# A change to a kernel

A Trainium2 kernel in raw Bass for eight cores. Each change is traced through the code before it is run; then its result is given, and at the end why.

## The inputs

From the reference program:

~~~python
kernel_name = 'mk_seq_preln_d1_jaxref_2048_e87a02'
def setup_inputs(seed: int = 0):
    np.random.seed(seed)
    _w = jnp.asarray
    def _L0_attn_setup():
        import jax, jax.numpy as jnp
        import numpy as np
        H, DH, DR = (16, 128, 64)
        DN = DH - DR
        EPS = 1e-06
        def rmsnorm(x, w):
            return x * jax.lax.rsqrt(jnp.mean(x * x, axis=-1, keepdims=True) + EPS) * w
        def apply_rope(x, f):
            B, S, Hh, dr = x.shape
            xp = x.reshape(B, S, Hh, dr // 2, 2)
            x0, x1 = (xp[..., 0], xp[..., 1])
            cos, sin = (f[..., 0], f[..., 1])
            r0 = x0 * cos - x1 * sin
            r1 = x0 * sin + x1 * cos
            return jnp.stack([r0, r1], axis=-1).reshape(B, S, Hh, dr)
        key = jax.random.key(seed)
        ks = jax.random.split(key, 6)
        B, S, D, DL = (2, 2048, 2048, 512)
        x = jax.random.normal(ks[0], (B, S, D), jnp.float32)
        pos = jnp.arange(S, dtype=jnp.float32)[:, None]
        inv = 1.0 / 10000.0 ** (jnp.arange(0, DR, 2, dtype=jnp.float32) / DR)
        theta = pos * inv
        freqs = jnp.stack([jnp.cos(theta), jnp.sin(theta)], axis=-1)
        sc = lambda k, sh: jax.random.normal(k, sh, jnp.float32) * 0.02
        wq_w = sc(ks[1], (H * DH, D))
        wq_b = jnp.zeros((H * DH,), jnp.float32)
        wkv_a_w = sc(ks[2], (DL, D))
        wkv_b_w = sc(ks[3], (2 * H * DH, DL))
        norm_w = jnp.ones((DL,), jnp.float32)
        out_w = sc(ks[4], (D, H * DH))
        out_b = jnp.zeros((D,), jnp.float32)
        return dict(x=x, freqs=freqs, wq_w=wq_w, wq_b=wq_b, wkv_a_w=wkv_a_w, wkv_b_w=wkv_b_w, norm_w=norm_w, out_w=out_w, out_b=out_b)
    _L0_attn_in = _L0_attn_setup()
    def _L0_ffn_setup():
        import jax, jax.numpy as jnp
        import numpy as np
        B, S, H, I = (1, 64, 2048, 6144)
        def _quantized_matmul(x, w, scale):
            wq = w.astype(jnp.float8_e4m3fn).astype(x.dtype)
            y = jnp.einsum('bsi,io->bso', x, wq)
            return y * scale
        key = jax.random.key(seed)
        ks = jax.random.split(key, 7)
        return {'x': jax.random.normal(ks[0], (B, S, H), dtype=jnp.float32), 'gate_w': jax.random.normal(ks[1], (H, I), dtype=jnp.float32) * 0.02, 'up_w': jax.random.normal(ks[2], (H, I), dtype=jnp.float32) * 0.02, 'down_w': jax.random.normal(ks[3], (I, H), dtype=jnp.float32) * 0.02, 'gate_scale': jax.random.uniform(ks[4], (I,), dtype=jnp.float32, minval=0.5, maxval=1.5), 'up_scale': jax.random.uniform(ks[5], (I,), dtype=jnp.float32, minval=0.5, maxval=1.5), 'down_scale': jax.random.uniform(ks[6], (H,), dtype=jnp.float32, minval=0.5, maxval=1.5)}
    _L0_ffn_in = _L0_ffn_setup()
    _d = {
        "L0_attn_x": _L0_attn_in["x"],
        "L0_attn_freqs": _L0_attn_in["freqs"],
        "L0_attn_wq_w": _L0_attn_in["wq_w"],
        "L0_attn_wq_b": _L0_attn_in["wq_b"],
        "L0_attn_wkv_a_w": _L0_attn_in["wkv_a_w"],
        "L0_attn_wkv_b_w": _L0_attn_in["wkv_b_w"],
        "L0_attn_norm_w": _L0_attn_in["norm_w"],
        "L0_attn_out_w": _L0_attn_in["out_w"],
        "L0_attn_out_b": _L0_attn_in["out_b"],
        "L0_ffn_gate_w": _L0_ffn_in["gate_w"],
        "L0_ffn_up_w": _L0_ffn_in["up_w"],
        "L0_ffn_down_w": _L0_ffn_in["down_w"],
        "L0_ffn_gate_scale": _L0_ffn_in["gate_scale"],
        "L0_ffn_up_scale": _L0_ffn_in["up_scale"],
        "L0_ffn_down_scale": _L0_ffn_in["down_scale"],
    }
    _x0 = _d["L0_attn_x"]
    _d["L0_attn_x"] = jax.random.normal(jax.random.fold_in(jax.random.key(seed), 1), (4, 2048, 2048), dtype=_x0.dtype)
    del _x0
    return _d
~~~

## The kernel

This version passes the check below. Parts that the changes do not touch are left out, as marked.

~~~python
import numpy as np
import ml_dtypes
import contextlib
import concourse.bass as bass
import concourse.mybir as mybir
from concourse.bass_utils import run_bass_kernel_spmd
from concourse.alu_op_type import AluOpType as Op
F32 = mybir.dt.float32
BF16 = mybir.dt.bfloat16
FP8 = mybir.dt.float8e4
I32 = mybir.dt.int32
AFT = mybir.ActivationFunctionType
# ... lines 13 to 68 left out
def head_plan(h):
    steps = [[] for _ in range(12)]
    ends = [[] for _ in range(12)]
    def put(s, job, b, lo, n):
        steps[s].append((job, b, lo, n))
        if lo + n == UNITS[job[0]]:
            ends[s].append(job)
    n = h + 1
    at = 0
# ... lines 78 to 95 left out
    if h == 15:
        for s, d, lo, n in ([(s, 0, 2 * s, 2) for s in range(6)] + [(s, 1, 3 * s - 18, 3) for s in range(6, 10)]
                            + [(10, 0, 12, 3), (11, 1, 12, 3)]):
            put(s, ("P", 0, d), 7 - d, lo, n)
# ... lines 100 to 107 left out
KIND_COUNT = {
    "T": lambda n, half: 2 * n + half + 1,
# ... lines 110 to 119 left out
def build_nc():
# ... lines 121 to 142 left out
    A = bass.AP
    place = [16512]
    def at(name, cols, dt, offset):
        return nc.alloc_sbuf_tensor_at(name, [128, cols], dt, offset=offset)
# ... lines 147 to 149 left out
    o_xqt = take(32768)
# ... lines 151 to 154 left out
    o_vb1 = take(16640)
    o_kb = take(8192)
    o_wq = take(12288)
    o_wk = take(2048)
    o_wv = take(8192)
    o_ksq = take(4096)
# ... lines 161 to 163 left out
    o_qb = take(4096)
    o_bc = take(8192)
    o_cf = take(1024)
    o_cb = take(1024)
    o_small = take(2816)
    XQT = at("XQT", 16384, BF16, o_xqt)
    OT = at("OT", 16384, BF16, o_ot)
    LATT = at("LATT", 8192, BF16, o_latt)
    VB = [at("VBa", 8320, BF16, o_vb0), at("VBb", 8320, BF16, o_vb1)]
    KB = [at("KBa", 2048, BF16, o_kb), at("KBb", 2048, BF16, o_kb + 4096)]
    QB = [at("QBa", 1024, BF16, o_qb), at("QBb", 1024, BF16, o_qb + 2048)]
    WQ = [at(f"WQ{i}", 2048, BF16, o_wq + 4096 * i) for i in range(3)]
    WK = [at(f"WK{i}", 512, BF16, o_wk + 1024 * i) for i in range(2)]
    WV = [at(f"WV{i}", 2048, BF16, o_wv + 4096 * i) for i in range(2)]
    KSQ = at("KSQ", 2048, BF16, o_ksq)
    QSQ = at("QSQ", 1024, BF16, o_qsq)
    ON = [at("ONa", 512, BF16, o_on), at("ONb", 512, BF16, o_on + 1024)]
    P = [at(f"P{i}", 1024, BF16, o_p + 2048 * i) for i in range(4)]
    X = [at(f"X{i}", 2048, F32, o_ot + 8192 * i) for i in range(4)]
    XOT = [at("XOTa", 4096, BF16, o_wq + 4096), at("XOTb", 4096, BF16, o_vb0 + 8320)]
    XOTL = at("XOTL", 8192, BF16, o_vb1)
    WKVA = [at(f"WKVA{i}", 2048, BF16, o_wolo + 4096 * i) for i in range(4)]
    WST = [at(f"WST{i}", 2048, F32, (o_vb0, o_vb1)[i // 2] + 8192 * (i % 2)) for i in range(4)]
    LATU = [at("LATUa", 2048, F32, o_wolo + 16384), at("LATUb", 2048, F32, o_bc)]
    LSQ = at("LSQ", 2048, BF16, o_wolo + 24576)
    DIAG = at("DIAG", 512, F32, o_wolo + 28672)
    XH = [at(f"XH{i}", 2048, BF16, o_ksq + 4096 * i) for i in range(4)]
    WO = ([at(f"WO{i}", 2048, BF16, o_wolo + 4096 * i) for i in range(8)]
          + [at(f"WO{8 + i}", 2048, BF16, o_vb0 + 4096 * i) for i in range(4)]
          + [at(f"WO{12 + i}", 2048, BF16, (o_wv, o_wv + 4096, o_wq + 4096, o_wq + 8192)[i]) for i in range(4)])
    RES = [at("RES0", 2048, F32, o_latt), at("RES1", 2048, F32, o_latt + 8192), at("RES2", 2048, F32, o_kb),
           at("RES3", 2048, F32, o_ksq)]
# ... lines 196 to 212 stand in the diff
    SR = [at(f"SR{i}", 2048, BF16, o_vb1 + 8192 + 4096 * i) for i in range(2)]
    T24 = [at(f"T24{i}", 1024, BF16, o_vb1 + (24832 + 2048 * i if i < 4 else 20736 + 2048 * (i - 4))) for i in range(6)]
    T1R = [at(f"T1R{i}", 1024, BF16, o_vb1 + 33024 + 2048 * i) for i in range(2)]
    T3R = [at(f"T3R{i}", 1024, BF16, o_vb1 + 37120 + 2048 * i) for i in range(2)]
    MU = at("MU", 1024, F32, o_vb1 + 41216)
    RB = [at(f"RB{i}", 1024, F32, o_vb1 + 47360 + 4096 * i) for i in range(2)]
    OB = [at(f"OB{i}", 1024, F32, o_vb1 + 63744 + 4096 * i) for i in range(2)]
    OUT4 = [OB[0], OB[1], MU, M5C]
    DSC = [at(f"DSC{i}", 512, F32, o_vb1 + 71936 + 2048 * i) for i in range(2)]
    OUTB = at("OUTB", 2048, F32, o_bc)
    CF = at("CF", 256, F32, o_cf)
    CB = at("CB", 512, BF16, o_cb)
    IDF, WQB, NORMW, GSC, USC = CF[:, 0:128], CF[:, 128:144], CF[:, 144:148], CF[:, 148:196], CF[:, 196:244]
    IDB, ONES, MASK = CB[:, 0:128], CB[:, 128:256], A(CB, 256, [[512, 128], [128, 2], [1, 128]])
    so = [o_small]
    def small(name, cols, dt=F32):
        so[0] += 32 * (-(-cols * 4 // 32))
        return at(name, cols, dt, so[0] - 32 * (-(-cols * 4 // 32)))
    C2s = small("C2s", 16)
    M2s = small("M2s", 128)
    C2Q = small("C2Q", 16)
    WROPE = small("WROPE", 16)
    WQBG = small("WQBG", 16)
    EPSC = small("EPSC", 2)
    BNS = [small("BNSa", 24), small("BNSb", 24)]
    MV = small("MV", 48)
    SD = small("SD", 24)
    RSTD = small("RSTD", 24)
    VE = small("VE", 16)
    SHIFT = small("SHIFT", 16)
    MINUS = small("MINUS", 1)
    HALF = small("HALF", 1)
    NM = small("NM", 2, BF16)
    M2 = small("M2", 1)
    DG = small("DG", 2, BF16)
# ... lines 248 to 257 left out
    PS = es.enter_context(nc.psum_tensor("PS", [128, 4096], F32))
    def bank(i, lo=0, hi=512):
        return PS[:, i * 512 + lo:i * 512 + hi]
# ... lines 261 to 270 left out
    d_turn = [sem("d_turn0"), sem("d_turn1")]
# ... lines 272 to 277 left out
    d_spill = [sem(f"d_spill{i}") for i in range(4)]
# ... lines 279 to 286 left out
    v_xh = sem("v_xh")
# ... lines 288 to 304 left out
    v_tb = sem("v_tb")
    v_s2 = sem("v_s2")
    v_s4 = sem("v_s4")
# ... lines 308 to 313 left out
    g_s1 = sem("g_s1")
    g_s3 = sem("g_s3")
# ... lines 316 to 360 left out
    t_m3 = sem("t_m3")
    t_m4 = sem("t_m4")
    t_m5 = sem("t_m5")
    t_m6 = sem("t_m6")
    t_m7 = sem("t_m7")
# ... lines 366 to 375 left out
    order = [(("T", n, half), 6 + half) for n in range(12) for half in range(2)]
    order += first_plan()
    for h in range(16):
        for st in PLAN[h][0]:
            order += [(job, b) for job, b, lo, _ in st if lo == 0]
# ... lines 381 to 405 left out
        qb, j = (0, s) if s < 4 else (1, s - 4)
# ... lines 407 to 413 left out
    def p_ap(gs, lo, n):
        return A(P[gs % 4], lo, [[1024, 128], [512, 2], [1, n]])
    def out_bank(t, d):
        return (7, 6, 0, 1)[d] if t == 0 else (2 + d) % 4
    def ffn_bank(u, which):
        return ((4, 5, 6, 7), (2, 3, 0, 1))[u % 2]["abcd".index(which)]
    def a_raw(u, row, half):
        lo = 2048 * row + 1024 * half
        return W8[u % 4][:, lo:lo + 1024]
    def s_sum(u, k):
        return WS[u % 2][:, 1024 * (k - 1):1024 * k]
# ... lines 425 to 427 left out
    def raw(k, row, half):
        lo = 2048 * row + 1024 * half
        return RW[k][:, lo:lo + 1024]
    def a_block(k, row, qb):
        return A(FUSE, (8 * k + row) * 1024 + qb * 512, [[49152, 128], [2048, 4], [1, 512]])
    def s_block(t, lo=0):
        return A(t, lo, [[t.shape[1], 128], [512, 4], [1, 512]])
# ... lines 435 to 437 left out
    OUT_ORDER = ((1, 1), (0, 0), (0, 1), (1, 0))
    OUT_BANK = (None, BA, BB, BC)
    def out_place(dram, n, t0=0, nt=4):
        g, i = divmod(n, 4)
        qb, half = OUT_ORDER[i]
        return A(dram, (qb * 4 + t0) * 128 * 2048 + half * 1024 + g * 256, [[2048, 128], [128 * 2048, nt], [1, 256]])
    def four_tiles(t, lo=0, nt=4):
        return A(t, lo, [[1024, 128], [256, nt], [1, 256]])
    def bank_tiles(b, nt=4):
        return A(PS, b * 512, [[4096, 128], [256, nt], [1, 256]])
    def scale_of(n, nt=4):
        g, i = divmod(n, 4)
        return A(DSC[g % 2], OUT_ORDER[i][1] * 256, [[512, 128], [0, nt], [1, 256]])
    def sync_prog(e):
# ... lines 452 to 456 left out
        def turn_late(n):
            e.wait_ge(*normalised(n))
            e.dma_start_transpose(out=A(XOTL, (n - 12) * 128, [[8192, 128], [512, 16], [1, 128]]),
# ... lines 460 to 462 left out
        for half in range(2):
            e.dma_start(out=X[0][:, half * 1024:(half + 1) * 1024],
                        in_=xq_d.ap()[0:128, half * 1024:(half + 1) * 1024]).then_inc(d_first[half], 16)
# ... lines 466 to 493 left out
        e.dma_start(out=OUTB[:, :], in_=A(outb_d, 0, [[0, 128], [1, 2048]])).then_inc(d_outb, 16)
        def load_res(t):
            e.dma_start(out=RES[t % 4][:, :], in_=xq_d.ap()[t * 128:(t + 1) * 128, :]).then_inc(d_r[t % 4], 16)
        def turn_heads(h, qb):
            e.wait_ge(v_on, 4 * h + 2 * qb + 2)
            e.dma_start_transpose(out=A(OT, h * 1024 + qb * 512, [[16384, 128], [128, 4], [1, 128]]),
# ... lines 500 to 512 left out
        for qb in range(2):
            e.wait_ge(d_heads[qb], 256)
        load_res(3)
        for t in range(8):
            e.wait_ge(v_add, 4 * (t + 1))
            e.dma_start(out=res_d.ap()[t * 128:(t + 1) * 128, :], in_=RES[t % 4][:, :]).then_inc(d_spill[t % 4], 16)
            e.wait_ge(v_xh, 16 - len(NORM_ON_ACT) + t + 1)
            e.dma_start_transpose(out=A(X2T, t * 128, [[16384, 128], [1024, 16], [1, 128]]),
                                  in_=XH2[t % 2][:, :]).then_inc(d_turn[t % 2], 16)
            if t < 4:
                e.wait_ge(d_spill[t % 4], 16)
                load_res(t + 4)
        for i in range(4):
            e.wait_ge(d_spill[i], 32)
        e.wait_ge(t_m3, 48)
        e.wait_ge(v_fuse, 96)
        def load_scale(g):
            e.dma_start(out=A(DSC[g % 2], 0, [[512, 128], [256, 2], [1, 256]]),
                        in_=A(dsc_d, g * 256, [[0, 128], [1024, 2], [1, 256]])).then_inc(d_dsc[g % 2], 16)
# ... lines 532 to 550 left out
    def gpsimd_prog(e):
        def rstd(n):
            e.wait_ge(v_var, n + 1)
            e.tensor_tensor(VE[:, n:n + 1], MV[:, 2 * n + 1:2 * n + 2], EPSC[:, 0:1], Op.add).then_inc(g_ve, 1)
            e.wait_ge(g_ve, n + 1)
            e.tensor_tensor(RSTD[:, n:n + 1], VE[:, n:n + 1], HALF[:, 0:1], Op.pow).then_inc(g_rstd, 1)
            if n in NORM_ON_ACT:
                e.tensor_tensor(SHIFT[:, n:n + 1], MV[:, 2 * n:2 * n + 1], MINUS[:, 0:1], Op.mult).then_inc(g_minus, 1)
                e.wait_ge(g_rstd, n + 1)
                e.wait_ge(g_minus, normalised(n)[1])
                e.tensor_tensor(SHIFT[:, n:n + 1], SHIFT[:, n:n + 1], RSTD[:, n:n + 1], Op.mult).then_inc(g_shift, 1)
# ... lines 562 to 568 left out
        def load_wo(c0, c1):
            for c in range(c0, c1):
# ... lines 571 to 573 left out
        def first_sums(u):
            e.wait_ge(d_gu[u % 4], 16 * (u // 4 + 1))
            if u >= 2:
                e.wait_ge(t_m5, u - 1)
                e.wait_ge(v_s2, u - 1)
            e.tensor_tensor(s_sum(u, 1), a_raw(u, 1, 0), a_raw(u, 1, 1), Op.add).then_inc(g_s1, 1)
            if u >= 2:
                e.wait_ge(t_m7, u - 1)
            e.tensor_tensor(s_sum(u, 3), a_raw(u, 0, 0), a_raw(u, 1, 0), Op.subtract).then_inc(g_s3, 1)
        def load_top(g, k):
            e.dma_start(out=RW[k][:, 0:2048], in_=dn_d.ap()[g, :, k * 4096:k * 4096 + 2048]).then_inc(d_rp[k], 16)
        def load_low(g, k):
            e.dma_start(out=RW[k][:, 2048:4096],
# ... lines 587 to 598 left out
        rstd(8)
        rstd(9)
        rstd(10)
        rstd(11)
        rstd(12)
        rstd(13)
        rstd(14)
        rstd(15)
        for h in range(1, 16):
            if h == 1:
                e.wait_ge(t_lat, 12)
            elif h >= 3:
                e.wait_ge(t_q, count(("Q", h - 3, 1)))
            e.dma_start(out=WQ[h % 3][:, :], in_=wq_d.ap()[h, :, :]).then_inc(d_wq[h % 3], 16)
            if h >= 2:
                e.wait_ge(t_k, count(("K", h - 2, 3)))
            e.dma_start(out=WK[h % 2][:, :], in_=wk_d.ap()[h, :, :]).then_inc(d_wk[h % 2], 16)
            if h in (1, 3, 7):
                g = (0, 1, 3, 7).index(h)
                if g >= 2:
                    e.wait_ge(t_v, count(("V", g - 2, 15)))
                e.dma_start(out=WV[g % 2][:, :], in_=wv_d.ap()[g, :, :]).then_inc(d_wv[g % 2], 16)
            if 4 <= h < 8:
                load_wo(2 * (h - 4), 2 * (h - 4) + 2)
        e.wait_ge(t_v, count(("V", 3, 15)))
        for c in range(8, 16):
            if c >= 14:
                e.wait_ge(t_q, count(("Q", c - 1, 1)))
            e.wait_ge(t_av, 144 + 3 * (c - 8))
            load_wo(c, c + 1)
        e.wait_ge(t_av, 192)
        for u in range(2):
# ... lines 631 to 642 stand in the diff
            e.wait_ge(v_s4, u - 1)
            if u < 46:
                load_unit(u + 2)
            else:
                load_top(0, u - 46)
                load_low(0, u - 46)
        e.wait_ge(t_m4, 47)
        e.wait_ge(v_s4, 47)
# ... lines 651 to 662 stand in the diff
            for k in range(6):
                i = 6 * g + k + 1
                e.wait_ge(t_e1, i)
                e.wait_ge(v_e1, i)
                e.wait_ge(v_e3, i)
                load_top(g + 1, k)
            for k in range(6):
                i = 6 * g + k + 1
                e.wait_ge(t_e2, i)
                e.wait_ge(t_e3, i)
                e.wait_ge(v_e4, i)
                load_low(g + 1, k)
        for k in range(6):
            e.wait_ge(d_rp[k], 64)
            e.wait_ge(d_rq[k], 64)
    def vector_prog(e):
        nch = [0]
        def chain(ins):
            nch[0] += 1
            ins.then_inc(v_chain, 1)
            e.wait_ge(v_chain, nch[0])
        def stats(n):
            if n > 0:
                e.wait_ge(d_x[n % 4], x_count(n))
            for k in range(4):
                if n == 0 and k % 2 == 0:
                    e.wait_ge(d_first[k // 2], 16)
                ins = e.bn_stats(BNS[n % 2][:, 6 * k:6 * k + 6], X[n % 4][:, k * 512:(k + 1) * 512])
            chain(ins)
            e.bn_aggr(MV[:, 2 * n:2 * n + 2], BNS[n % 2][:, 0:24]).then_inc(v_var, 1)
        def normalise(n):
            e.wait_ge(g_rstd, n + 1)
            if n >= 4:
                e.wait_ge(t_t, count(("T", n - 4, 1)))
            e.tensor_scalar(XH[n % 4][:, :], X[n % 4][:, :], MV[:, 2 * n:2 * n + 1], RSTD[:, n:n + 1],
                            Op.subtract, Op.mult).then_inc(v_xh, 1)
        def diagonal(tb):
# ... lines 700 to 704 left out
            for i in range(4):
                ins = e.tensor_scalar(DIAG[:, i * 128:(i + 1) * 128], IDF, RSL[:, 4 * tb + i:4 * tb + i + 1], None,
                                      Op.mult)
            ins.then_inc(v_diag, 1)
        def latent(tb):
            e.wait_ge(t_bc, tb + 1)
            for dl in range(4):
                e.wait_ge(s_lat, 4 * tb + dl + 1)
                e.tensor_mul(LATT[:, dl * 2048 + tb * 512:dl * 2048 + tb * 512 + 512],
                             LATU[tb % 2][:, dl * 512:(dl + 1) * 512], bank(5)).then_inc(v_latt, 1)
        def evict(job):
            kind = job[0]
            b = ring(job)
            if kind == "Q":
                _, h, qb = job
                e.wait_ge(t_q, count(job))
                e.tensor_scalar(QB[h % 2][:, qb * 512:(qb + 1) * 512], bank(b), WROPE[:, h:h + 1],
                                WQBG[:, h:h + 1], Op.mult, Op.add).then_inc(v_q, 1)
# ... lines 723 to 730 left out
            elif kind == "V":
# ... lines 732 to 735 left out
                e.tensor_copy(A(VB[g % 2], tt * 4 * VW, [[8320, 128], [VW, 4], [1, 128]]),
                              bank(b)).then_inc(v_v, 1)
            elif kind == "N":
                e.wait_ge(t_n, count(job))
                e.tensor_reduce(NM[:, 0:1], bank(b, 0, 16), AX.X, Op.max)
                e.tensor_reduce(NM[:, 1:2], bank(b, 16, 24), AX.X, Op.max).then_inc(v_n, 1)
            elif kind == "X":
                e.wait_ge(t_x, count(job))
                chain(e.tensor_reduce(M2[0:2, 0:1], PS[0:2, b * 512:b * 512 + 128], AX.X, Op.max))
                e.tensor_scalar(DG[0:2, 0:2], IDF[0:2, 0:2], M2[0:2, 0:1], None, Op.mult).then_inc(v_x, 1)
            elif kind == "Y":
                h = job[1]
                e.wait_ge(t_y, count(job))
                chain(e.tensor_copy(NBS[:, 0:2], bank(b, 0, 2)))
                chain(e.tensor_scalar(XX[:, 0:1], NBS[:, 0:1], NBS[:, 1:2], None, Op.mult))
                chain(e.tensor_scalar(Y0[:, 0:1].bitcast(I32), XX[:, 0:1].bitcast(I32), 1, None,
                                      Op.logical_shift_right))
                chain(e.tensor_scalar(Y0[:, 0:1].bitcast(I32), Y0[:, 0:1].bitcast(I32), float(SQRT_MAGIC), None,
                                      Op.add))
                chain(e.reciprocal(YR[:, 0:1], Y0[:, 0:1]))
                chain(e.scalar_tensor_tensor(YT[:, 0:1], XX[:, 0:1], YR[:, 0:1], Y0[:, 0:1], Op.mult, Op.add))
                if h >= 2:
                    e.wait_ge(s_exp, 12 * (h - 1))
                e.tensor_scalar(NEGB[:, h % 2:h % 2 + 1], YT[:, 0:1], -0.5 * SS * ROUND_UP, None, Op.mult).then_inc(v_y, 1)
# ... lines 760 to 764 left out
        def heads_out(gs):
# ... lines 766 to 771 left out
            chain(e.reciprocal(RL[:, 2 * bk:2 * bk + 2], A(PS, b * 512 + 128, [[4096, 128], [256, 2]])))
            if bk == 0 and h > 0:
                e.wait_ge(d_heads[qb], 16 * h)
            for k in range(2):
                ins = e.tensor_scalar(ON[qb][:, (2 * bk + k) * 128:(2 * bk + k + 1) * 128],
                                      bank(b, 256 * k, 256 * k + 128), RL[:, 2 * bk + k:2 * bk + k + 1], None, Op.mult)
# ... lines 778 to 786 left out
        def value_ones():
            for g in range(2):
                e.wait_ge(t_lat, 16)
                e.memset(A(VB[g], 128, [[8320, 128], [VW, 64]]), 1.0).then_inc(v_ones, 1)
# ... lines 791 to 832 left out
        latent(3)
        evict(PLANNED[13])
        evict(PLANNED[14])
        evict(PLANNED[15])
        evict(PLANNED[16])
        evict(PLANNED[17])
        evict(PLANNED[18])
        evict(PLANNED[19])
        evict(PLANNED[20])
        evict(PLANNED[22])
        evict(PLANNED[21])
        evict(PLANNED[23])
        evict(PLANNED[24])
        def add(t, d):
            r = RES[t % 4]
            if d == 0:
                e.wait_ge(v_res, t + 1)
            e.wait_ge(t_p, 4 * t + d + 1)
            e.tensor_add(r[:, d * 512:(d + 1) * 512], bank(out_bank(t, d)), r[:, d * 512:(d + 1) * 512]).then_inc(v_add, 1)
            e.wait_ge(v_add, 4 * t + d + 1)
            ins = e.bn_stats(BNS[t % 2][:, 6 * d:6 * d + 6], r[:, d * 512:(d + 1) * 512])
            if d == 3:
                chain(ins)
                e.bn_aggr(MV[:, 32 + 2 * t:34 + 2 * t], BNS[t % 2][:, 0:24]).then_inc(v_var, 1)
        def second_sum(u):
            e.wait_ge(g_s1, u + 1)
            if u >= 2:
                e.wait_ge(t_m6, u - 1)
                e.wait_ge(v_s4, u - 1)
            e.tensor_tensor(s_sum(u, 2), s_sum(u, 1), a_raw(u, 0, 0), Op.subtract).then_inc(v_s2, 1)
        def fourth_sum(u):
            e.wait_ge(v_s2, u + 1)
# ... lines 865 to 878 stand in the diff
                e.wait_ge(d_r[t % 4], 16 * (t // 4 + 1))
            r = RES[t % 4][:, q * 512:(q + 1) * 512]
            ins = e.tensor_add(r, r, OUTB[:, q * 512:(q + 1) * 512])
            if q == 3:
                ins.then_inc(v_res, 1)
        mask(0)
        for h in range(16):
            for s in range(12):
                gs = h * 12 + s
                for part in DVE_ORDER:
                    if part == "evict":
                        for job in PLAN[h][1][s]:
                            evict(job)
                    elif part == "mask" and gs + 1 < 192:
                        mask(gs + 1)
                    elif part == "heads" and gs > 0:
                        heads_out(gs - 1)
                if h == 15 and 6 <= s < 10:
                    residual(0, s - 6)
        heads_out(191)
        for t in range(8):
# ... lines 900 to 905 stand in the diff
            if t >= 2:
# ... lines 907 to 937 stand in the diff
            e.scalar_tensor_tensor(fuse_at(p, row, qb), up, USC[:, io:io + 1], SIL[2 * row + qb][:, :],
                                   Op.mult, Op.mult).then_inc(v_fuse, 1)
        def first_fold(p):
            e.wait_ge(v_fuse, 4 * p + 4)
            e.tensor_tensor(fuse_at(p, 0, 1), fuse_at(p, 0, 1), fuse_at(p, 1, 1), Op.add).then_inc(v_f1, 1)
        def second_fold(p):
            e.wait_ge(v_f1, p + 1)
            e.tensor_tensor(fuse_at(p, 0, 1), fuse_at(p, 0, 1), fuse_at(p, 0, 0), Op.subtract).then_inc(v_f2, 1)
        def t1_down(g, k):
            i = 6 * g + k
            e.wait_ge(d_rp[k], 16 * (g + 1))
            if i >= 2:
                e.wait_ge(t_e5, i - 1)
                e.wait_ge(v_e2, i - 1)
            e.tensor_tensor(T1R[i % 2][:, :], raw(k, 0, 1), raw(k, 0, 0), Op.subtract).then_inc(v_e1, 1)
        def t2_down(g, k):
            i = 6 * g + k
            e.wait_ge(d_rq[k], 16 * (g + 1))
            e.wait_ge(v_e1, i + 1)
            if g > 0:
                e.wait_ge(t_e4, i - 5)
            e.tensor_tensor(T24[k][:, :], raw(k, 1, 1), T1R[i % 2][:, :], Op.subtract).then_inc(v_e2, 1)
        def t3_down(g, k):
            i = 6 * g + k
            e.wait_ge(d_rq[k], 16 * (g + 1))
            if i >= 2:
                e.wait_ge(t_e7, i - 1)
            e.tensor_tensor(T3R[i % 2][:, :], raw(k, 1, 1), raw(k, 0, 1), Op.subtract).then_inc(v_e3, 1)
        def t4_down(g, k):
            i = 6 * g + k
            e.wait_ge(v_e2, i + 1)
            e.wait_ge(t_e6, i + 1)
            e.tensor_tensor(T24[k][:, :], raw(k, 1, 0), T24[k][:, :], Op.subtract).then_inc(v_e4, 1)
        def s1_down(g, k):
# ... lines 972 to 977 left out
            e.tensor_tensor(s_block(SR[k % 2]), a_block(k, 0, 1), a_block(k, 0, 0), Op.add).then_inc(v_sr, 1)
        def s4_down(g, k):
# ... lines 980 to 984 left out
            e.tensor_tensor(s_block(SR[k % 2]), a_block(k, 1, 0), a_block(k, 0, 1), Op.subtract).then_inc(v_sr, 1)
        def s3_down(k):
            e.wait_ge(t_m3, 48)
            e.wait_ge(v_f2, 4 * k + 4)
            e.tensor_tensor(s_block(S3K, 2048 * k), a_block(k, 1, 1), a_block(k, 0, 1), Op.subtract).then_inc(v_sk, 1)
        def scaled(n):
# ... lines 991 to 1000 left out
            e.tensor_tensor(four_tiles(OUT4[i]), src, scale_of(n), Op.mult).then_inc(v_free[i], 1)
# ... lines 1002 to 1019 left out
        for u in range(48):
            p, up = divmod(u, 2)
            if u == 16:
                e.wait_ge(d_spill[0], 32)
                e.wait_ge(d_spill[1], 32)
# ... lines 1025 to 1027 left out
            e.wait_ge(t_m6, u + 1)
            e.tensor_add(U2[:, :], bank(ffn_bank(u, "b")), M1C[up][:, :]).then_inc(v_u2, 1)
# ... lines 1030 to 1035 left out
            e.wait_ge(t_m7, u + 1)
# ... lines 1037 to 1039 left out
            e.tensor_add(U3[:, :], bank(ffn_bank(u, "c")), U2[:, :]).then_inc(v_u3, 1)
            e.wait_ge(t_m5, u + 1)
            e.wait_ge(v_u3, u + 1)
            c22, c21, c12 = (U3, U3, U3) if up else CG
            e.tensor_add(c22[:, :], bank(ffn_bank(u, "d")), U3[:, :]).then_inc(v_c22, 1)
            if up:
# ... lines 1046 to 1048 left out
                fuse(p, 0, 0, bank(ffn_bank(u, "a")), 2)
# ... lines 1050 to 1060 left out
            e.tensor_add(c21[:, :], bank(ffn_bank(u, "c")), U2[:, :]).then_inc(v_c21, 1)
# ... lines 1062 to 1064 left out
            e.wait_ge(t_m3, u + 1)
            if up:
                e.wait_ge(v_fuse, 4 * p + 3)
            e.tensor_add(c12[:, :], bank(ffn_bank(u, "d")), U2[:, :]).then_inc(v_c12, 1)
# ... lines 1069 to 1108 left out
        for part in range(2):
            e.wait_ge(t_e4, 24 + part)
            e.tensor_tensor(four_tiles(M5C, 512 * part, 2), bank_tiles(BC + part, 2), scale_of(15, 2),
                            Op.mult).then_inc(v_free[3], 1)
# ... lines 1113 to 1116 left out
    def scalar_prog(e):
# ... lines 1118 to 1121 left out
        def transposed(n):
            if n == 8:
                e.wait_ge(s_cast, 4)
            for half in range(2):
                job = ("T", n, half)
                e.wait_ge(t_t, count(job))
                if n < 8:
                    out = A(XQT, half * 8 * 1024 + n * 128, [[16384, 128], [1024, 8], [1, 128]])
                else:
                    out = A(XOT[half], (n - 8) * 128, [[4096, 128], [512, 8], [1, 128]])
# ... lines 1132 to 1138 left out
        def lat_out(tb, dl):
# ... lines 1140 to 1142 left out
            e.activation(LSQ[:, dl * 512:(dl + 1) * 512], bank(lat_bank(tb, dl)), AFT.Square).then_inc(s_lsq, 1)
            if tb > 1:
                e.wait_ge(v_latt, 4 * (tb - 1))
            e.activation(LATU[tb % 2][:, dl * 512:(dl + 1) * 512], bank(lat_bank(tb, dl)), AFT.Identity,
# ... lines 1147 to 1150 left out
        def rms(tb):
            e.wait_ge(t_ss, tb + 1)
            e.activation(SDL[:, 4 * tb:4 * tb + 4], bank(4, 0, 4), AFT.Sqrt, bias=EPSC[:, 1:2],
                         scale=1.0 / 512).then_inc(s_rs, 1)
        def evict(job):
            if job[0] == "K":
                _, h, tb = job
                e.wait_ge(t_k, count(job))
                e.activation(KB[h % 2][:, tb * 512:(tb + 1) * 512], bank(ring(job)), AFT.Identity).then_inc(s_k, 1)
            elif job[0] == "V" and value_on_act(job[1], job[2]):
                _, g, tt = job
                e.wait_ge(t_v, count(job))
                e.activation(A(VB[g % 2], tt * 4 * VW, [[8320, 128], [VW, 4], [1, 128]]), bank(ring(job)),
                             AFT.Identity).then_inc(s_v, 1)
        def exps(gs):
# ... lines 1166 to 1172 left out
            e.activation(p_ap(gs, off, w), A(PS, (gs % 2) * 1024 + off, [[4096, 128], [512, 2], [1, w]]), AFT.Exp,
# ... lines 1174 to 1242 left out
        def keep_m1(u):
# ... lines 1244 to 1246 left out
            e.activation(M1C[u % 2][:, :], bank(ffn_bank(u, "a")), AFT.Identity).then_inc(s_m1, 1)
        def silu(p, row, qb, gate):
            io = 2 * p + row
            e.activation(SIL[2 * row + qb][:, :], gate, AFT.Silu, scale=GSC[:, io:io + 1]).then_inc(s_silu, 1)
        keep_m1(0)
        keep_m1(1)
        for u in range(48):
            if u >= 2:
                keep_m1(u)
            if u % 2 == 0:
# ... lines 1257 to 1262 left out
                silu(p, 0, 0, bank(ffn_bank(u, "a")))
# ... lines 1264 to 1276 left out
    def tensor_prog(e):
# ... lines 1278 to 1281 left out
        def rope_sum():
            e.wait_ge(v_c2, 1)
            e.matmul(bank(5, 0, 16), M2s[0:64, :], C2Q[0:64, 0:16], start=True, stop=True).then_inc(t_rope, 1)
        def transposes(n, xh):
            e.wait_ge(*normalised(n))
            for half in range(2):
                job = ("T", n, half)
                ring_free(job)
                for k in range(8):
                    c = half * 8 + k
                    mm = e.matmul(bankb(ring(job))[:, k * 128:(k + 1) * 128], xh[:, c * 128:(c + 1) * 128], IDB,
                                  is_transpose=True, start=(k == 0), stop=(k == 7))
                mm.then_inc(t_t, 1)
# ... lines 1295 to 1300 left out
        def lat(tb, dl, lo=0, hi=512):
            if lo == 0:
# ... lines 1303 to 1308 left out
            if tb < 3:
                e.wait_ge(s_t, 8 * tb + hi // 64)
            else:
                for i in range(hi // 128):
                    e.wait_ge(d_late[i], 16)
            for c in range(16):
                x = XQT[:, c * 1024 + tb * 512 + lo:c * 1024 + tb * 512 + hi] if tb < 2 else xh_block(c, tb)
                mm = e.matmul(bank(lat_bank(tb, dl), lo, hi), WKVA[dl][:, c * 128:(c + 1) * 128], x,
                              start=(c == 0), stop=(c == 15))
            if hi == 512:
                mm.then_inc(t_lat, 1)
        def sumsq(tb):
# ... lines 1321 to 1323 left out
            for i in range(4):
                for dl in range(4):
                    mm = e.matmul(bank(4, i, i + 1), LSQ[:, dl * 512 + i * 128:dl * 512 + (i + 1) * 128], ONES[:, 0:1],
                                  start=(i == 0 and dl == 0), stop=(dl == 3), skip_group_check=True)
            mm.then_inc(t_ss, 1)
        def broadcast(tb):
# ... lines 1330 to 1332 left out
            e.matmul(bank(5), ONEF[:, :], DIAG[:, :], start=True, stop=True).then_inc(t_bc, 1)
        def work(job, lo, n):
            kind = job[0]
            b = ring(job)
            last = lo + n == UNITS[kind]
            if lo == 0:
# ... lines 1339 to 1343 left out
            if kind == "Q":
                _, h, qb = job
                if lo == 0 and qb == 0:
                    e.wait_ge(d_wq[h % 3], 16 * (h // 3 + 1))
                for c in range(lo, lo + n):
                    mm = e.matmul(bank(b), WQ[h % 3][:, c * 128:(c + 1) * 128], xh_block(c, qb),
                                  start=(c == 0), stop=(c == 15))
            elif kind == "K":
                _, h, tb = job
                if lo == 0 and tb == 0:
                    e.wait_ge(d_wk[h % 2], 16 * (h // 2 + 1))
                if lo == 0 and h == 0:
                    e.wait_ge(v_latt, 4 * (tb + 1))
                for dl in range(lo, lo + n):
                    mm = e.matmul(bank(b), WK[h % 2][:, dl * 128:(dl + 1) * 128],
                                  LATT[:, dl * 2048 + tb * 512:dl * 2048 + tb * 512 + 512],
                                  start=(dl == 0), stop=(dl == 3))
            elif kind == "V":
                _, g, tt = job
                if lo == 0 and tt == 0:
                    e.wait_ge(d_wv[g % 2], 16 * (g // 2 + 1))
                if lo == 0 and g == 0:
                    e.wait_ge(v_latt, 4 * (tt // 4 + 1))
                for dl in range(lo, lo + n):
                    mm = e.matmul(bank(b), LATT[:, dl * 2048 + tt * 128:dl * 2048 + (tt + 1) * 128],
                                  WV[g % 2][:, dl * 512:(dl + 1) * 512], start=(dl == 0), stop=(dl == 3))
            elif kind == "N":
                h = job[1]
                if lo == 0:
                    e.wait_ge(v_ksq, h + 1)
                    e.wait_ge(v_qsq, h + 1)
                for k in range(8 * lo, 8 * (lo + n)):
                    sq = KSQ[:, k * 128:(k + 1) * 128] if k < 16 else QSQ[:, (k - 16) * 128:(k - 15) * 128]
                    mm = e.matmul(bank(b, k, k + 1), sq, ONES[:, 0:1], start=(k == 0), stop=(k == 23))
            elif kind == "X":
                e.wait_ge(v_n, job[1] + 1)
                mm = e.matmul(PS[0:2, b * 512:b * 512 + 128], NM[:, 0:2], IDB, start=True, stop=True)
            elif kind == "Y":
                e.wait_ge(v_x, job[1] + 1)
                mm = e.matmul(bank(b, 0, 2), CB[0:2, 128:256], DG[0:2, 0:2], start=True, stop=True)
            else:
                _, t, d = job
                for c in range(lo, lo + n):
# ... lines 1387 to 1390 left out
                    mm = e.matmul(bank(b), OT[:, c * 1024 + t * 128:c * 1024 + (t + 1) * 128],
                                  WO[c][:, d * 512:(d + 1) * 512], start=(c == 0), stop=(c == 15))
            if last:
                mm.then_inc(ENDED[kind], 1)
        def scores(gs):
# ... lines 1396 to 1401 left out
            for o in range(2):
                mm = e.matmul(PS[:, (gs % 2) * 1024 + o * 512 + off:(gs % 2) * 1024 + o * 512 + 512],
                              KB[h % 2][:, o * 1024 + j * 128:o * 1024 + (j + 1) * 128],
                              QB[h % 2][:, qb * 512 + off:qb * 512 + 512], start=True, stop=True)
            mm.then_inc(t_s, 1)
        def values(gs):
# ... lines 1408 to 1420 left out
            for i in range(i0, 4):
# ... lines 1422 to 1424 left out
                for o in range(2):
                    mm = e.matmul(bank(4 + bk, 256 * (i % 2), 256 * (i % 2) + 129),
                                  P[gs % 4][:, o * 512 + i * 128:o * 512 + (i + 1) * 128],
                                  A(VB[g % 2], ((o * 8 + j) * 4 + h % 4) * VW, [[8320, 128], [1, 129]]),
                                  start=(j == 0 and o == 0 and i % 2 == 0),
                                  stop=(j == 4 * qb + i and o == 1), skip_group_check=True)
            mm.then_inc(t_av, 1)
        e.wait_ge(d_idb, 16)
        def first(i):
# ... lines 1434 to 1455 left out
        first(0)
# ... lines 1457 to 1462 left out
        first(1)
        first(2)
        transposes(10, XH[2])
        sumsq(1)
        first(3)
        first(4)
        transposes(11, XH[3])
        first(5)
# ... lines 1471 to 1473 left out
        first(6)
        lat(2, 2)
        first(7)
        first(8)
        lat(2, 3)
        first(9)
        sumsq(2)
        first(10)
# ... lines 1482 to 1487 left out
        first(11)
        first(12)
        broadcast(3)
        first(13)
        first(14)
        first(15)
        first(16)
        first(17)
        first(18)
        first(19)
        first(20)
        first(21)
        first(22)
        first(23)
        first(24)
        scores(0)
        for h in range(16):
            for s in range(12):
                gs = h * 12 + s
                if gs + 1 < 192:
                    scores(gs + 1)
                for job, _, lo, n in PLAN[h][0][s]:
                    work(job, lo, n)
                if gs > 0:
                    values(gs - 1)
        values(191)
        work(("P", 0, 0), 15, 1)
        work(("P", 0, 1), 15, 1)
        for t in range(8):
            for d in range(4):
                if t == 0 and d < 2:
                    continue
                if t == 0:
                    e.wait_ge(s_exp, 191)
                elif t == 1 and d < 2:
                    e.wait_ge(s_exp, 192)
                else:
                    e.wait_ge(v_add, 4 * (t - 1) + d + 1)
                if t == 4 and d == 0:
                    e.wait_ge(d_heads[1], 256)
                for c in range(16):
# ... lines 1529 to 1543 stand in the diff
                e.wait_ge(v_fuse if u % 2 else s_silu, 4 * (u // 2) - 2)
            product(u, "a", a_raw(u, 0, 0), x2(0, 0), True).then_inc(t_m1, 1)
        def m2(u):
            e.wait_ge(s_m1, u + 1)
            product(u, "a", a_raw(u, 0, 1), x2(1, 0), False).then_inc(t_m2, 1)
        def m6(u):
            e.wait_ge(v_s2, u + 1)
            if u >= 2:
                e.wait_ge(v_u2, u - 1)
            product(u, "b", s_sum(u, 2), ts(T2), True).then_inc(t_m6, 1)
        def m7(u):
            e.wait_ge(g_s3, u + 1)
            if u >= 2:
                e.wait_ge(v_c21, u - 1)
            product(u, "c", s_sum(u, 3), x2(0, 1), True).then_inc(t_m7, 1)
        def m5(u):
# ... lines 1560 to 1566 stand in the diff
        def m3(u):
            e.wait_ge(v_s4, u + 1)
            e.wait_ge(v_c22, u + 1)
            product(u, "d", s_sum(u, 4), x2(1, 1), False).then_inc(t_m3, 1)
        for i in range(2):
            e.wait_ge(d_turn[i], 32)
        m1(0)
        e.wait_ge(v_add, 32)
# ... lines 1575 to 1586 stand in the diff
        m7(1)
        m5(1)
        m4(1)
        m3(1)
        for u in range(2, 48):
            m1(u)
            m6(u)
            m7(u)
            m5(u)
            m2(u)
            m4(u)
            m3(u)
        def fused(row, qb):
            return lambda k, j, t: FUSE[:, (2 * (4 * k + j) + row) * 1024 + qb * 512 + t * 128:
                                        (2 * (4 * k + j) + row) * 1024 + qb * 512 + (t + 1) * 128]
        def summed(k, j, t):
            return SR[k % 2][:, j * 512 + t * 128:j * 512 + (t + 1) * 128]
        def third(k, j, t):
            return S3K[:, (4 * k + j) * 512 + t * 128:(4 * k + j) * 512 + (t + 1) * 128]
        def chunk(b, k, rows, cols, first, t0=0, t1=4):
            for t in range(t0, t1):
                for j in range(4):
                    mm = e.matmul(bank(b + t // 2, 256 * (t % 2), 256 * (t % 2) + 256), rows(k, j, t),
                                  cols[:, 256 * j:256 * (j + 1)],
                                  start=(first and k == 0 and j == 0 and t % 2 == 0), stop=(k == 5 and j == 3),
                                  skip_group_check=True)
            return mm
        def e1(g, k):
            e.wait_ge(d_rp[k], 16 * (g + 1))
            e.wait_ge(v_fuse, 16 * (k + 1))
            if k == 0:
                if g == 0:
# ... lines 1619 to 1690 left out
def kernel(L0_attn_x, L0_attn_freqs, L0_attn_wq_w, L0_attn_wq_b, L0_attn_wkv_a_w,
# ... lines 1692 to 1698 left out
    def strips(w, n, width):
        k = w.shape[1] // 128
        return con(w.reshape(n, width, k, 128).transpose(0, 3, 2, 1)).reshape(n, 128, k * width)
# ... lines 1702 to 1749 left out
~~~

## The check

Each version is built for the chip and then run in the instruction-level simulator with its race detector on. The run must end, and the outputs must be finite and agree with the reference within bounds. A version can fail by a data race, a semaphore race, a deadlock, NaN or inf, wrong values, a read of memory that it has not written, or a refusal by the build. The simulator fills memory that was never written with NaN and refuses most reads of bytes that still belong to an earlier tile.

## Change 1, to the kernel above

~~~diff
--- before.py
+++ after.py
@@ -196,17 +196,17 @@
     XH2 = [at("XHa", 2048, BF16, o_p), at("XHb", 2048, BF16, o_p + 4096)]
     X2T = at("X2T", 16384, BF16, o_xqt)
     W8 = [at(f"W8{i}", 4096, FP8, (o_vb1, o_vb1 + 4096, o_p, o_p + 4096)[i]) for i in range(4)]
-    WS = [at("WSa", 4096, BF16, o_vb1 + 8192), at("WSb", 4096, BF16, o_ksq)]
-    T1 = at("T1", 4096, BF16, o_wq)
+    WS = [at("WSa", 4096, BF16, o_vb1 + 8192), at("WSb", 4096, BF16, o_kb)]
+    T1 = [at("T1a", 2048, BF16, o_wq), at("T1b", 2048, BF16, o_qb)]
     T2 = at("T2", 4096, BF16, o_wq + 8192)
-    T4 = at("T4", 4096, BF16, o_kb)
+    T4 = at("T4", 4096, BF16, o_ksq)
     M1C = [at("M1Ca", 512, F32, o_wv + 2048), at("M1Cb", 512, F32, o_bc + 6144)]
     U2 = at("U2", 512, F32, o_wv + 4096)
     U3 = at("U3", 512, F32, o_wv + 6144)
     CG = [at(f"CG{i}", 512, F32, o_bc + 2048 * i) for i in range(3)]
     FUSE = at("FUSE", 49152, BF16, o_ot)
-    SIL = [at(f"SIL{i}", 512, BF16, o_qb + 1024 * i) for i in range(4)]
-    RW = [at(f"RW{i}", 4096, FP8, (o_vb1, o_vb1 + 4096, o_vb1 + 55552, o_vb1 + 16640, o_vb1 + 59648, o_xqt + 24576)[i])
+    SIL = [at(f"SIL{i}", 512, BF16, o_wq + 4096 + 1024 * i) for i in range(4)]
+    RW = [at(f"RW{i}", 4096, FP8, (o_vb1, o_vb1 + 4096, o_vb1 + 55552, o_vb1 + 59648, o_vb1 + 16640, o_xqt + 24576)[i])
           for i in range(6)]
     S3K = at("S3K", 12288, BF16, o_xqt)
     M5C = at("M5C", 1024, F32, o_xqt + 28672)
@@ -631,12 +631,12 @@
             e.wait_ge(v_add, 8 + 4 * u)
             load_unit(u)
         first_sums(0)
-        for i in range(2):
-            e.wait_ge(d_turn[i], 64)
+        e.wait_ge(d_turn[0], 64)
         load_unit(2)
+        e.wait_ge(d_spill[2], 32)
+        first_sums(1)
+        e.wait_ge(d_turn[1], 64)
         load_unit(3)
-        e.wait_ge(d_spill[3], 32)
-        first_sums(1)
         for u in range(2, 48):
             first_sums(u)
             e.wait_ge(t_m4, u - 1)
@@ -651,12 +651,12 @@
         load_top(0, 2)
         load_low(0, 2)
         e.wait_ge(t_m4, 48)
+        e.wait_ge(v_s4, 48)
         load_top(0, 3)
         load_low(0, 3)
-        e.wait_ge(v_s4, 48)
+        e.wait_ge(t_m3, 48)
         load_top(0, 4)
         load_low(0, 4)
-        e.wait_ge(t_m3, 48)
         load_top(0, 5)
         load_low(0, 5)
         for g in range(3):
@@ -865,14 +865,31 @@
             if u >= 2:
                 e.wait_ge(t_m3, u - 1)
             e.tensor_tensor(s_sum(u, 4), a_raw(u, 0, 1), s_sum(u, 2), Op.subtract).then_inc(v_s4, 1)
+        def x2_part(half, qb, c0, n, lo, width):
+            return A(X2T, (8 * half + c0) * 1024 + 512 * qb + lo, [[16384, 128], [1024, n], [1, width]])
+        def t1_part(i, lo, width):
+            return A(T1[i], lo, [[2048, 128], [512, 4], [1, width]])
+        def t_part(t, c0, n, lo, width):
+            return A(t, c0 * 512 + lo, [[4096, 128], [512, n], [1, width]])
         def t1_sum(k):
-            e.tensor_tensor(A(T1, k * 128, [[4096, 128], [512, 8], [1, 128]]),
-                            A(X2T, 512 + k * 128, [[16384, 128], [1024, 8], [1, 128]]),
-                            A(X2T, k * 128, [[16384, 128], [1024, 8], [1, 128]]), Op.subtract).then_inc(v_tb, 1)
-        def t2_sum(k):
-            e.tensor_tensor(A(T2, k * 128, [[4096, 128], [512, 8], [1, 128]]),
-                            A(X2T, 8 * 1024 + 512 + k * 128, [[16384, 128], [1024, 8], [1, 128]]),
-                            A(T1, k * 128, [[4096, 128], [512, 8], [1, 128]]), Op.subtract).then_inc(v_tb, 1)
+            for i in range(2):
+                e.tensor_tensor(t1_part(i, k * 128, 128), x2_part(0, 1, 4 * i, 4, k * 128, 128),
+                                x2_part(0, 0, 4 * i, 4, k * 128, 128), Op.subtract).then_inc(v_tb, 1)
+        def t2_sum(lo, width):
+            for i in range(2):
+                e.tensor_tensor(t_part(T2, 4 * i, 4, lo, width), x2_part(1, 1, 4 * i, 4, lo, width),
+                                t1_part(i, lo, width), Op.subtract).then_inc(v_tb, 1)
+        def t3_sum(k):
+            e.tensor_tensor(x2_part(0, 1, 0, 8, k * 128, 128), x2_part(1, 1, 0, 8, k * 128, 128),
+                            x2_part(0, 1, 0, 8, k * 128, 128), Op.subtract).then_inc(v_tb, 1)
+        def t4_sum(lo, width):
+            e.tensor_tensor(t_part(T4, 0, 8, lo, width), x2_part(1, 0, 0, 8, lo, width),
+                            t_part(T2, 0, 8, lo, width), Op.subtract).then_inc(v_tb, 1)
+        def early_sums(k):
+            e.wait_ge(d_turn[k % 2], 48 + 16 * (k // 2))
+            t1_sum(k)
+            e.wait_ge(v_tb, 3 * k + 2)
+            t3_sum(k)
         def residual(t, q):
             if q == 0:
                 e.wait_ge(d_outb, 16)
@@ -900,6 +917,12 @@
             r = RES[t % 4]
             for d in range(4):
                 add(t, d)
+                if t == 6 and d == 2:
+                    early_sums(0)
+                if t == 7 and d == 1:
+                    early_sums(1)
+                if t == 7 and d == 2:
+                    early_sums(2)
             e.wait_ge(v_var, 16 + t + 1)
             e.wait_ge(s_sd, t + 1)
             chain(e.reciprocal(RSTD[:, 16 + t:17 + t], SD[:, 16 + t:17 + t]))
@@ -907,31 +930,27 @@
                 e.wait_ge(d_turn[t % 2], 16 * (t // 2))
             e.tensor_scalar(XH2[t % 2][:, :], r[:, :], MV[:, 32 + 2 * t:33 + 2 * t], RSTD[:, 16 + t:17 + t],
                             Op.subtract, Op.mult).then_inc(v_xh, 1)
-            if t < 7:
+            if t < 6:
                 for q in range(4):
                     residual(t + 1, q)
-            if t == 5:
+            if t == 3:
                 second_sum(0)
                 fourth_sum(0)
-        for i in range(2):
-            e.wait_ge(d_turn[i], 48 + 16 * (i == 0))
-        for k in range(3):
-            t1_sum(k)
-        for k in range(3):
-            e.wait_ge(v_tb, k + 1)
-            t2_sum(k)
+            if t == 5:
+                for q in range(4):
+                    residual(7, q)
+        e.wait_ge(v_tb, 8)
+        t2_sum(0, 384)
+        e.wait_ge(v_tb, 11)
+        e.wait_ge(d_spill[3], 32)
+        t4_sum(0, 384)
         e.wait_ge(d_turn[1], 64)
         t1_sum(3)
-        e.wait_ge(v_tb, 7)
-        t2_sum(3)
-        b12 = A(X2T, 512, [[16384, 128], [1024, 8], [1, 512]])
-        b22 = A(X2T, 8 * 1024 + 512, [[16384, 128], [1024, 8], [1, 512]])
-        b21 = A(X2T, 8 * 1024, [[16384, 128], [1024, 8], [1, 512]])
-        e.tensor_tensor(b12, b22, b12, Op.subtract).then_inc(v_tb, 1)
-        e.wait_ge(v_tb, 8)
-        e.wait_ge(d_spill[2], 32)
-        e.tensor_tensor(A(T4, 0, [[4096, 128], [512, 8], [1, 512]]), b21,
-                        A(T2, 0, [[4096, 128], [512, 8], [1, 512]]), Op.subtract).then_inc(v_tb, 1)
+        e.wait_ge(v_tb, 14)
+        t2_sum(384, 128)
+        t3_sum(3)
+        e.wait_ge(v_tb, 16)
+        t4_sum(384, 128)
         def fuse(p, row, qb, up, n):
             e.wait_ge(s_silu, 4 * p + n)
             io = 2 * p + row
@@ -1529,15 +1548,17 @@
                     mm = e.matmul(bank(out_bank(t, d)), OT[:, c * 1024 + t * 128:c * 1024 + (t + 1) * 128],
                                   WO[c][:, d * 512:(d + 1) * 512], start=(c == 0), stop=(c == 15))
                 mm.then_inc(t_p, 1)
-        def product(u, which, weights, moving, first):
+        def product(u, which, weights, moving, first, lo=0, hi=512):
             for c in range(8):
-                mm = e.matmul(bank(ffn_bank(u, which)), weights[:, c * 128:(c + 1) * 128], moving(c),
+                mm = e.matmul(bank(ffn_bank(u, which), lo, hi), weights[:, c * 128:(c + 1) * 128], moving(c)[:, lo:hi],
                               start=(first and c == 0), stop=(c == 7), skip_group_check=True)
             return mm
         def x2(half, qb):
             return lambda c: X2T[:, (8 * half + c) * 1024 + qb * 512:(8 * half + c) * 1024 + qb * 512 + 512]
         def ts(t):
             return lambda c: t[:, c * 512:(c + 1) * 512]
+        def ts1(c):
+            return T1[c // 4][:, (c % 4) * 512:(c % 4 + 1) * 512]
         def m1(u):
             e.wait_ge(d_gu[u % 4], 16 * (u // 4 + 1))
             if u >= 2:
@@ -1560,7 +1581,7 @@
             e.wait_ge(g_s1, u + 1)
             if u >= 2:
                 e.wait_ge(v_c12, u - 1)
-            product(u, "d", s_sum(u, 1), ts(T1), True).then_inc(t_m5, 1)
+            product(u, "d", s_sum(u, 1), ts1, True).then_inc(t_m5, 1)
         def m4(u):
             e.wait_ge(v_u3, u + 1)
             product(u, "c", a_raw(u, 1, 1), ts(T4), False).then_inc(t_m4, 1)
@@ -1575,12 +1596,18 @@
         m1(1)
         m2(0)
         m2(1)
-        e.wait_ge(v_tb, 8)
-        m6(0)
-        e.wait_ge(v_tb, 9)
-        m7(0)
-        m5(0)
-        e.wait_ge(v_tb, 10)
+        e.wait_ge(v_s2, 1)
+        e.wait_ge(g_s3, 1)
+        e.wait_ge(v_tb, 11)
+        product(0, "b", s_sum(0, 2), ts(T2), True, 0, 384)
+        product(0, "c", s_sum(0, 3), x2(0, 1), True, 0, 384)
+        product(0, "d", s_sum(0, 1), ts1, True, 0, 384)
+        e.wait_ge(v_tb, 16)
+        product(0, "b", s_sum(0, 2), ts(T2), False, 384, 512).then_inc(t_m6, 1)
+        e.wait_ge(v_tb, 17)
+        product(0, "c", s_sum(0, 3), x2(0, 1), False, 384, 512).then_inc(t_m7, 1)
+        product(0, "d", s_sum(0, 1), ts1, False, 384, 512).then_inc(t_m5, 1)
+        e.wait_ge(v_tb, 18)
         m4(0)
         m3(0)
         m6(1)
~~~

### Trace

1. The hunks, in order.
- Allocations: WSb moves ksq→kb. T1 splits into T1a (wq) and T1b (qb). T4 moves kb→ksq, and SIL moves qb→wq+4096. RW3 and RW4 swap places.
- GpSimd start: unit 2 needs only `d_turn[0]`, `first_sums(1)` needs `d_spill[2]`, and unit 3 comes last.
- GpSimd end: `v_s4` 48 now precedes RW3, and `t_m3` 48 precedes RW4.
- Vector helpers: T1 and T3 sums are cut by 128-column piece, T2 and T4 sums into columns 0–384 and 384–512, with new `v_tb` counts.
- Vector tile loop: early sums sit inside tiles 6 and 7, `second_sum(0)`/`fourth_sum(0)` move to t=3, and `residual(7)` moves to t=5.
- Tensor: `product` gets lo/hi, and unit 0 runs as columns 0–384 and then 384–512 on banks 5, 6, 7.

2. Byte map relative to o_vb1, from the takes and the literal offsets of RB, OB and DSC: kb 16640, wq 24832, wk 37120, wv 39168, ksq 47360, p 55552, qb 63744, bc 67840. Then WSb is 16640–24832, T1a 24832–28928, SIL 28928–33024, T2 33024–41216, M1Ca from 41216, T4 47360–55552, W8[2..3] 55552–63744 and T1b 63744–67840. These FFN buffers are disjoint. The total footprint does not grow.

3. Do early sums destroy output weights still in use? WO14 is at wq+4096 and WO15 at wq+8192. T1a ends at wq+4096, and T1b lies on QB. The last QB read is `scores(191)`. The last WQ[0] read is Q of head 15. `add(6,2)` has waited on `t_p` 27, and TensorE matmuls complete in program order, so both are finished. T2 covers WO15 and half of WO12, but `t2_sum` is issued after `add(7,3)`, which waits `t_p` 32. Closed.

4. Are tile arrivals counted right? Tile t adds 16 to `d_turn[t % 2]`. `early_sums(0)` needs tiles 0 and 4, and tile 4 is the third on semaphore 0, so 48. k=1 needs tiles 1 and 5: semaphore 1 at 48. k=2 needs tiles 2 and 6: `48 + 16 * (2 // 2)` = 64. k=3 waits `d_turn[1]` 64. XH2 reuse keeps each semaphore to one transpose in flight at a time, through `16 * (t // 2)`.

5. Can those waits deadlock? At t=6, d=2 vector needs tile 4's transpose; sync issues it after `v_add` 20 and tile 4's `v_xh`, both past. At t=7, d=1 it needs tile 5. At t=7, d=2 it needs tile 6, whose `v_add` 28 and `v_xh` came before tile 7. Sync blocks on `v_add` 32 only afterwards. TensorE's tile 7 products wait only for tile 6's adds. No cycle.

6. The `v_tb` ledger.
- early 0: T1 gives 1, 2; wait 2; T3 gives 3.
- early 1: 4, 5; wait `3*1+2` = 5; then 6.
- early 2: 7, 8; wait 8; then 9.
- `t2_sum(0,384)`: 10, 11. Wait 11. `t4_sum`: 12.
- `t1_sum(3)`: 13, 14. Wait 14. `t2_sum(384,128)`: 15, 16. `t3_sum(3)`: 17. Wait 16. `t4_sum`: 18.

T3 overwrites half 0, qb 1 in X2T, which T1 reads; the waits 2, 5 and 8 keep T1 first. For k=3, wait 14 does so. T2 reads half 1, qb 1, which T3 does not write. The formulas match the old ones: T3 is b22−b12, T2 is b22−T1, T4 is b21−T2.

7. TensorE's thresholds. At 11, T2 and T1 columns 0–384 and X2T's T3 pieces 0–2 (9) are written. At 16, T2's tail is ready. At 17, T3's tail is ready, with T1's tail at 14. At 18, all of T4 is ready. Pieces still being written meanwhile are columns 384–512, disjoint from what is read. `g_s1` is no longer waited directly, but `v_s2` 1 follows `second_sum(0)`, which waits `g_s1` 1. `ts1` picks `T1[c // 4]` with block c%4, matching `t1_part(i)` for chunks 4i..4i+3.

8. Does the split accumulation lose values? In bank 5, the first matmul has `start` and writes columns 0–384 on all partitions. The Trainium skill's PSUM page says this clears the bits of the whole 2 KiB bank, and that a matmul without the flag overwrites where the bit is clear. The tail has `first=False`: c=0 overwrites columns 384–512, and c=1..7 add. No second start falls in that bank. Banks 6 and 7 do the same, and `t_m6`, `t_m7`, `t_m5` rise only on the tail. `m4(0)` then accumulates on a complete bank 6.

9. WSb on RES2. Tile 6 is its last holder. `first_sums(1)` follows `d_turn[0]` 64, which requires the `v_xh` of tile 6 and hence vector's last read of RES2, and follows `d_spill[2]` 32. Both readers are done. `second_sum(1)` comes after `g_s1` 2. Unit 2 goes to o_p = XH2[0], released by `d_turn[0]` 64; unit 3 on XH2[1] has `d_turn[1]` 64.

10. T4 on RES3. `t4_sum(0,384)` has `d_spill[3]` 32. Vector's own normalisation of tile 7 read RES3 earlier in its FIFO, and the wait for `v_tb` 11 covers later instructions. T4 is written by the vector only after the release.

11. Moves within the tile loop. `second_sum(0)` at t=3 waits on GpSimd, which needs `v_add` 8 and 12 before its loads; 16 is already issued. `load_unit`'s body is left out, so waits inside it are unseen. `residual(7)` at t=5 waits `d_r[3]` 32, loaded after tile 3's spill. `v_res` becomes 7 then 8, as `add(6,0)` and `add(7,0)` require.

12. The down-projection reuse. RW3 is now W8[3], used by unit 47: `t_m4` 48 covers m1, m2 and, through m7, `g_s3`; `v_s4` 48 covers both vector sums. RW4 is now WSb's first half: `t_m3` 48 follows m6 and m5, with `v_s4` before it. T24[4..5] lie on WSb's second half, read by m7 and m3; `t2_down` needs `d_rq[4]` or `d_rq[5]`, loaded after `t_m3` 48. RB now lies on T4; its loads are left out, but sync's printed `t_m3` 48 wait precedes the load helpers, and m4 precedes m3. OB[0] now lies on T1b, last read by m5(47), and what is written to it are down-projection results.

13. T24[2] and T24[3] now lie on SIL, which `fuse` reads on vector. Would `t2_down(0,2)` precede unit 47's last `fuse`? The calls are in lines left out. RW3's load waits `t_m4` 48, late in unit 47, and both accesses are on vector's FIFO. No printed line shows a wrong order.

14. Forecast: every count and reuse on the printed lines agrees. The riskiest new access is T24[4..5] over WSb, closed by the moved `e.wait_ge(t_m3, 48)`. What remains is the unseen place of `t2_down` against the last SIL reads. A pass is expected.

Verdict before the run: it passes the check (chance of passing: 83 in 100).

### Result

The version passed the check. It also gave the right result on a Trainium2 chip.

## Why change 1 passed

A near version failed with a data race:

~~~text
RaceCondition: Single-core race (core 0)
WRITE(WSb_118) without proper synchronization with prior op READ(RES2_108) which is DVE instruction #830, but this WRITE is only synchronized with DVE instructions through #826.
Prior Instruction I-2784 : DVE TensorScalarPtr out=[dt.bfloat16@XHa_110_set:[[2048, 128], [1, 2048]]] in=[dt.float32@RES2_108_set:[[2048, 128], [1, 2048]], dt.float32@MV_173_set+44:[[48, 128], [1, 1]], dt.float32@RSTD_175_set+22:[[24, 128], [1, 1]]] op0=AluOpType.subtract reverse0=False op1=AluOpType.mult reverse1=False apply_transpose=False is_tensor_scalar_addr=False is_scalar_tensor_tensor=False is_tensor_tensor_scan=False negate_second_output=False  update:S[v_xh]++1
[cut]
~~~

From that version to this one:

~~~diff
--- before.py
+++ after.py
@@ -632,8 +632,8 @@
             load_unit(u)
         first_sums(0)
+        e.wait_ge(d_turn[0], 64)
+        load_unit(2)
         e.wait_ge(d_spill[2], 32)
         first_sums(1)
-        e.wait_ge(d_turn[0], 64)
-        load_unit(2)
         e.wait_ge(d_turn[1], 64)
         load_unit(3)
~~~

Moving WSb onto `o_kb` puts it on RES2, whose last user is tile 6. Two readers of that tile must be done first: the spill DMA, and the vector engine's last read, the normalisation that writes XHa. `e.wait_ge(d_spill[2], 32)` covers only the first, because sync issues that DMA after `e.wait_ge(v_add, 4 * (t + 1))`, here 28. `e.wait_ge(d_turn[0], 64)` covers the second: tile 6's transpose is issued after a `v_xh` wait that counts tile 6's normalisation, and 64 is its completion.

In this version that wait stands before `first_sums(1)`, Pool's first write of WSb.

The near version placed it after. The message names the pair: a WSb write against instruction #830, the `TensorScalarPtr` reading RES2, MV column 44 (32+2·6) and RSTD column 22 (16+6), so tile 6. Synchronisation reached #826, which by count is likely the `tensor_add` of `add(6,3)`: that call's `bn_stats` and `bn_aggr`, and the reciprocal that follows the call, are the three instructions before #830.

The kernel before the change kept WSb on RES3 and waited for both `d_turn` semaphores first. The rule, from the code and the message, is that a spill's completion orders the DMA and what sync had waited for before its issue, not a vector read that sync had not waited for.

The trace in hindsight. The forecast was right. Step 9 decided it: it followed `d_turn[0]` 64 back to tile 6's `v_xh` and the last RES2 read, and paired it with `d_spill[2]` 32. The final step named another access, T24[4..5], as riskiest. Step 7 leaves out one write: `t4_sum(0, 384)` also writes T4's columns 0–384 while the first products may run, but those products do not read T4. Step 13 rested on left-out calls, and its quoted gate, RW3's load after `t_m4` 48, bears only on T24[3]; T24[2] depends on RW2, loaded before that wait. Step 11 also left `load_unit` unseen. The passing run settles both doubts for the checker.

To carry over. When a scratch buffer moves onto a region that a DMA spills and another engine also reads, list every last reader and check that the new writer's waits, before its first write, cover each one. Of another engine's accesses, a spill's completion covers only those that its issuing engine was synchronized with at its issue.
